# A change to a kernel

A Trainium2 kernel in raw Bass. Each change is traced through the code before it is run; then its result is given, and at the end why.

## The inputs

From the reference program:

~~~python
kernel_name = 'mk_decoder_preln_d1_seqx_r4_f2b62f'
~~~

The reference program's inputs, by name, type and shape:

~~~text
x: float32 [16, 128, 512]
ctx_2048: float32 [16, 128, 512]
mask_BxS2_ik0: int32 [16, 128]
L0_attn_time_maa_x: float32 [1, 1, 512]
L0_attn_time_maa_w: float32 [1, 1, 512]
L0_attn_time_maa_k: float32 [1, 1, 512]
L0_attn_time_maa_v: float32 [1, 1, 512]
L0_attn_time_maa_r: float32 [1, 1, 512]
L0_attn_time_maa_g: float32 [1, 1, 512]
L0_attn_time_maa_w1: float32 [512, 160]
L0_attn_time_maa_w2: float32 [5, 32, 512]
L0_attn_time_decay: float32 [1, 1, 512]
L0_attn_time_decay_w1: float32 [512, 64]
L0_attn_time_decay_w2: float32 [64, 512]
L0_attn_time_faaaa: float32 [8, 64]
L0_attn_W_r: float32 [512, 512]
L0_attn_W_k: float32 [512, 512]
L0_attn_W_v: float32 [512, 512]
L0_attn_W_g: float32 [512, 512]
L0_attn_W_o: float32 [512, 512]
L0_attn_ln_gamma: float32 [512]
L0_attn_ln_beta: float32 [512]
L0_xattn_Wq: float32 [512, 512]
L0_xattn_bq: float32 [512]
L0_xattn_Wk: float32 [512, 512]
L0_xattn_bk: float32 [512]
L0_xattn_Wv: float32 [512, 512]
L0_xattn_bv: float32 [512]
L0_xattn_Wo: float32 [512, 512]
L0_xattn_bo: float32 [512]
L0_xattn_ln_gamma: float32 [512]
L0_xattn_ln_beta: float32 [512]
L0_xattn_residual_scale: float32 []
L0_ffn_w1: float32 [2048, 512]
L0_ffn_b1: float32 [2048]
L0_ffn_w2: float32 [512, 2048]
L0_ffn_b2: float32 [512]
~~~

## The kernel

This version passes the check below. Parts that the changes do not touch are left out, as marked.

~~~python
# ... lines 1 to 3 stand in the diff
from concourse import mybir
F32 = mybir.dt.float32
F32R = mybir.dt.float32r
BF16 = mybir.dt.bfloat16
I32 = mybir.dt.int32
I16 = mybir.dt.int16
ALU = mybir.AluOpType
ACT = mybir.ActivationFunctionType
AX_X = mybir.AxisListType.X
B, T, C = 16, 128, 512
P = 128
NC = C // P
PAIRS = B // 2
# ... lines 17 to 49 left out
def rwkv_parts(nc, a, x_out, persist, space, psum, ctx, late, semaphores):
# ... lines 51 to 63 left out
    S = sb("S", [P, NC, 2 * T])
    y = sb("y", [P, 2, C])
    half = {"r": (sb("xrh", [P, NC, 2 * T], F32R), sb("xrl", [P, NC, 2 * T], F32R))}
# ... lines 67 to 93 left out
    for n in "kvg":
        half[n] = (sb(f"x{n}h", [P, NC, 2 * T], F32R), sb(f"x{n}l", [P, NC, 2 * T], F32R))
# ... lines 96 to 100 left out
    raw_g = space.over("raw_g", [P, NC, C], F32, "S")
    X0, X1 = psum["X0"], psum["X1"]
    X2, L = (psum["S"][:, n:n + 2, :].rearrange("p j c -> p (j c)") for n in (0, 2))
    wload = {n: kept(f"wload_{n}") if n in "kr" else sem(f"wload_{n}") for n in "krvgo"}
    wsplit_hi = sem("wsplit_hi")
    wsplit_lo = sem("wsplit_lo")
# ... lines 107 to 137 left out
    lo_ready = sem("lo_ready")
# ... lines 139 to 145 left out
    g_ready, k_ready, v_ready, r_ready = (sem(f"{n}_ready") for n in "gkvr")
# ... lines 147 to 167 left out
    z_affine = sem("z_affine")
    z_gated = sem("z_gated")
    y_turned = sem("y_turned")
    zh_ready = sem("zh_ready")
    zl_ready = sem("zl_ready")
    o_done = sem("o_done")
    xr_in = sem("xr_in")
    x1_ready = sem("x1_ready")
# ... lines 176 to 186 left out
    diagonal = masks[:, len(LEVELS) - 1:len(LEVELS) + 1, :].rearrange("p n t -> p (n t)")
    z = y[:, :, :].rearrange("p b c -> p (b c)").rearrange("p (k t) -> p k t", k=NC)
    w2_pieces = ((PY[:, :, :].rearrange("p k t -> p (k t)"), 0, 2),
                 (y[:, :, :].rearrange("p b c -> p (b c)"), 2, 4),
                 (S[:, :, :].rearrange("p k t -> p (k t)"), 4, 5))
    stage = {"k": A_flat, "r": K_flat, "v": A_flat, "g": raw_g[:, :, :].rearrange("p k c -> p (k c)"), "o": A_flat}
    split_order = "krvgo"
# ... lines 194 to 199 stand in the diff
    def level_D(i, side):
        return D_all(i).rearrange("p (n two) -> p n two", two=2)[:, :, side]
    def tokens(t, i, side):
        return t.rearrange("p (n two m) -> p n two m", two=2, m=LEVELS[i])[:, :, side, :]
    def head_rows(par):
        return slice(N * par, N * par + N)
    def half_rows(side):
        return slice(HALF * side, HALF * side + HALF)
# ... lines 208 to 217 left out
    def last_projections(p, q):
        return p is None and q == PAIRS - 1
    def last_levels(q, r):
        return q is None and r == PAIRS - 1
    def run(step):
        for s in range(PAIRS + 3):
            step(*(s - d if 0 <= s - d < PAIRS else None for d in range(4)))
    def sync(sp, x, ffn, done):
# ... lines 226 to 240 left out
        def load_part(p, part):
            if p > 0 or part > 0:
                sp.wait_ge(wch_used, 4 * p + part)
            sp.dma_start(wch[:, :], a["wff"][p, :, FF // 4 * part:FF // 4 * (part + 1)]).then_inc(wch_in, 16)
        def step(n, p, q, r):
            if r is not None and r > 0:
                sp.wait_ge(x1_ready, r)
                sp.dma_start(o_v[r - 1], y[:, :, :]).then_inc(x1_out, 16)
            if last_projections(p, q):
# ... lines 250 to 259 left out
                sp.wait_ge(lo_ready, 4 * PAIRS)
# ... lines 261 to 269 left out
            if p is not None:
                if p == 0:
                    sp.wait_ge(w2_lo, 3)
                    sp.dma_start(chunks(stage["g"]), weights_v["g"]).then_inc(wload["g"], 16)
                load_part(p, 0)
                if p == 0:
                    sp.wait_ge(wsplit_lo, 1)
                    sp.dma_start(chunks(stage["v"]), weights_v["v"]).then_inc(wload["v"], 16)
                load_part(p, 1)
            if q == 0:
                sp.wait_ge(wsplit_lo, 3)
                sp.dma_start(chunks(stage["o"]), weights_v["o"]).then_inc(wload["o"], 16)
# ... lines 282 to 288 stand in the diff
        run(step)
        sp.wait_ge(x1_ready, PAIRS)
        sp.dma_start(o_v[PAIRS - 1], y[:, :, :]).then_inc(x1_out, 16)
        x["early"](2)
        sp.wait_ge(x1_out, 16 * PAIRS)
        sp.wait_ge(o_done, PAIRS)
        x["run"](ffn, done)
    def gpsimd(pool, x, ffn):
        def step(n, p, q, r):
            if r is not None:
                pool.wait_ge(y_var, r + 1)
                pool.tensor_tensor(sm[:, 2, :], sm[:, 1, :], mhalf[:, 0:2 * H], ALU.pow).then_inc(y_rstd, 1)
            if n is not None:
                pool.wait_ge(var_eps, n + 1)
                pool.tensor_tensor(rsf[:, :], vef[:, :], mhalf[:, 0:2], ALU.pow).then_inc(rstd, 1)
            if n == 0:
                pool.wait_ge(w2_in, 3 * 16)
                for w in "kr":
                    pool.dma_start(chunks(stage[w]), weights_v[w]).then_inc(wload[w], 16)
            if q == 0:
                pool.wait_ge(wsplit_lo, 5)
                pool.memset(A_flat, 0.0).then_inc(zeroed, 1)
            if last_projections(p, q):
                x["rstd"](0)
            if last_levels(q, r):
                x["rstd"](1)
        pool.wait_ge(mhalf_in, 16)
        run(step)
        x["run"](ffn)
    def scalar(act, x, ffn):
        def split_weight(n):
# ... lines 320 to 322 left out
            act.activation(W[n][0][:, :, :], chunks(stage[n]), ACT.Copy).then_inc(wsplit_hi, 1)
        def abs_sum(p, part):
            act.wait_ge(wch_in, 64 * p + 16 * (part + 1))
            at = 4 * p + part
            act.activation(wch[:, :], wch[:, :], ACT.Abs, accum_out=persist["abs_sum"][:, at:at + 1]).then_inc(wch_used, 1)
        def stack_rows(j, at):
            act.activation(stack[at:at + D_MIX, j, :], a4[D_MIX * j:D_MIX * j + D_MIX, :], ACT.Copy).then_inc(stacked, 1)
        def stack_first(p):
# ... lines 331 to 341 left out
            for quarter in range(4):
                act.activation(a5[0:D_MIX, HALF * quarter:HALF * quarter + HALF],
                               X0[D_MIX * quarter:D_MIX * quarter + D_MIX, C:C + HALF], ACT.Tanh).then_inc(a_tanh, 1)
# ... lines 345 to 347 left out
        def stack_last(p):
            act.wait_ge(a_tanh, 5 * (p + 1))
            for at in (0, 2 * D_MIX):
                act.activation(stack[at:at + D_MIX, 4, :], a5[0:D_MIX, :], ACT.Copy).then_inc(g_stacked, 1)
        def hi(p, j):
# ... lines 353 to 359 left out
            act.activation(half[n][0][:, :, :], xf[(j + 1) % 2][:, :, :], ACT.Copy).then_inc(hi_ready, 1)
        def accept_wide(r, i):
            act.wait_ge(level_half, 2 * (STEPS * r + i + 1))
            if i == STEPS - 1:
                for b in range(2):
                    act.activation(across[:, :, b, :, :], last_level_ps()[half_rows(b), :, :, :], ACT.Copy).then_inc(A_wide, 1)
# ... lines 366 to 368 left out
            for side in range(2):
                rows = slice(HALF * side, HALF * side + m)
                out = within[rows, :, :, :, m:HALF].rearrange("p a b k m -> p (a b k) m")
                got = level_ps(i)[rows, :, :, :, :].rearrange("p a b k m -> p (a b k) m")
                act.activation(out, got, ACT.Copy).then_inc(A_wide, 1)
        def step(n, p, q, r):
            first = p == 0
            f, s_, t_ = p is not None, q is not None, r is not None
            if t_:
                act.wait_ge(bonus_turned, r + 1)
                act.activation(turned_bonus[:, :], X0[:, C:C + 2 * T], ACT.Copy).then_inc(bonus_out, 1)
# ... lines 380 to 388 left out
            if f:
# ... lines 390 to 394 left out
                act.activation(xn_now(), X1[:, :].rearrange("p (g t) -> p g t", t=T), ACT.Copy).then_inc(xnT_ready, 1)
                if first:
                    act.wait_ge(w2_in, 3 * 16)
                    for raw, j0, j1 in w2_pieces:
                        act.activation(w2s[:, j0:j1, :].rearrange("d j c -> d (j c)"), raw[0:MIX_ROWS, 0:C * (j1 - j0)], ACT.Copy).then_inc(w2_hi, 1)
                else:
                    abs_sum(p, 0)
            if s_:
                act.wait_ge(k_done, q + 1)
                if q == 0:
                    act.wait_ge(wsplit_lo, 2)
# ... lines 406 to 408 left out
                act.activation(K[:, q % 2, :], X0[:, :], ACT.Copy).then_inc(k_ready, 1)
            if f:
                stack_first(p)
            if t_:
# ... lines 413 to 424 left out
            if s_:
# ... lines 426 to 428 left out
                act.activation(R[:, :, :].rearrange("p g t -> p (g t)"), X1[:, :], ACT.Copy).then_inc(r_ready, 1)
# ... lines 430 to 436 left out
            if last_projections(p, q):
                act.wait_ge(k_done, PAIRS)
                x["split_weight"]("q")
            if t_:
# ... lines 441 to 444 left out
                act.activation(y[:, :, :].rearrange("p b c -> p (b c)"), X2[:, :], ACT.Copy).then_inc(y_ready, 1)
# ... lines 446 to 451 left out
            if last_projections(p, q):
# ... lines 453 to 472 left out
            if s_:
                act.wait_ge(v_done, q + 1)
                if q > 0:
                    act.wait_ge(y_done, q)
                act.activation(V[:, :, :].rearrange("p b c -> p (b c)"), X0[:, :], ACT.Copy).then_inc(v_ready, 1)
            if t_:
                act.wait_ge(y_turned, r + 1)
# ... lines 480 to 503 stand in the diff
                abs_sum(p, 2)
            if n is not None:
                act.wait_ge(shifted, n + 1)
                for b in range(2):
                    act.activation(xt[:, b, :], xt[:, b, :], ACT.Identity, bias=shf[:, b:b + 1], scale=rsf[:, b:b + 1]).then_inc(xn_ready, 1)
            if f:
                abs_sum(p, 3)
# ... lines 511 to 517 left out
        run(step)
        x["run"](ffn)
    def tensor(pe, x, ffn):
# ... lines 521 to 542 left out
        def channel_major(n, ps, m):
            xh, xl = half[n]
            for k in range(NC):
                mm = product(pe, ps[:, 2 * T * m:2 * T * (m + 1)],
                             (W[n][0][:, k, P * m:P * m + P], W[n][1][:, k, P * m:P * m + P]),
                             (xh[:, k, :], xl[:, k, :]), k == 0, k == NC - 1)
            return mm
# ... lines 550 to 563 left out
        def values(part):
            for h in range(H):
                if part == 0:
# ... lines 567 to 570 left out
                mm = within_rows(part, 0, h, h == 0, h == H - 1)
            if part == 1:
# ... lines 573 to 575 left out
        def level(r, i):
            if i == 0:
                pe.wait_ge(k_ready, r + 1)
                pe.wait_ge(r_ready, r + 1)
            if i == 0:
                pe.wait_ge(ew_ready, NC * (r + 1))
                if r > 0:
                    pe.wait_ge(A_wide, 4 * r)
            elif i == 1:
                if r > 0:
                    pe.wait_ge(x1_ready, r)
            else:
                pe.wait_ge(A_part, 5 * r + i - 1)
            ps = level_ps(i)
            for part in range(2):
                if i > 0:
                    pe.wait_ge(R_up, 12 * r + 2 * i - 1 + part)
                    pe.wait_ge(K_up, 12 * r + 2 * i - 1 + part)
                for k in range(NC // 2 * part, NC // 2 * (part + 1)):
                    for b in range(2):
                        g = 2 * k + b
                        if i == STEPS - 1:
                            for par in range(2):
                                mm = pe.matmul(last_level_ps()[half_rows(b), par, k, :], K[head_rows(par), r % 2, T * g:T * g + HALF],
                                               R[head_rows(par), g, half_rows(1)], start=True, stop=True)
                            continue
                        for side in range(2):
                            for par in range(2):
                                at = T * g + HALF * side
                                mm = pe.matmul(ps[half_rows(side), par, b, k, :], K[head_rows(par), r % 2, at:at + HALF],
                                               right_tokens(par, g, side, i), start=True, stop=True)
                mm.then_inc(level_half, 1)
        def step(n, p, q, r):
            f, s_, t_ = p is not None, q is not None, r is not None
            if t_:
# ... lines 611 to 614 left out
                for k in range(NC):
                    mm = pe.matmul(X0[XD * k:XD * k + XD, C:C + 2 * T], usel[:, k, :], PY[:, k, :], start=True, stop=True)
                mm.then_inc(bonus_turned, 1)
            def first_k():
                if q == 0:
                    pe.wait_ge(wsplit_lo, 1)
                else:
                    pe.wait_ge(g_ready, q)
                pe.wait_ge(lo_ready, 4 * q + 1)
                pe.wait_ge(mix_ready, 5 * q + 3)
                channel_major("k", X0, 0)
            if q == 0:
                first_k()
                channel_major("k", X0, 1)
                channel_major("k", X0, 2)
                channel_major("k", X0, 3).then_inc(k_done, 1)
# ... lines 631 to 641 left out
            if t_:
                level(r, 0)
            if s_ and q > 0:
                channel_major("k", X0, 1)
            if t_:
                level(r, 1)
            if last:
                x["turn_x"](0)
            if t_:
                pe.wait_ge(bonus_out, r + 1)
            if s_ and q > 0:
                channel_major("k", X0, 2)
            if t_:
# ... lines 655 to 659 left out
                level(r, 2)
# ... lines 661 to 663 left out
            if s_ and q > 0:
                channel_major("k", X0, 3).then_inc(k_done, 1)
            if t_:
                level(r, 3)
            if last:
                x["q_chunk"](0, 1)
            if s_:
                if f:
                    pe.wait_ge(xnT_ready, p + 1)
                pe.wait_ge(lo_ready, 4 * (q + 1))
                if q == 0:
                    pe.wait_ge(wsplit_lo, 2)
                channel_major("r", X1, 2)
            if t_:
                level(r, 4)
            if last:
                x["q_chunk"](0, 2)
            if s_:
                channel_major("r", X1, 3)
            if f:
# ... lines 684 to 692 left out
                for k in range(NC):
                    for quarter in range(4):
                        mm = pe.matmul(X0[D_MIX * quarter:D_MIX * quarter + D_MIX, C:C + HALF], w1[:, k, 4 * D_MIX:5 * D_MIX],
                                       xf[0][:, k, HALF * quarter:HALF * quarter + HALF], start=k == 0, stop=k == NC - 1)
                mm.then_inc(a1_done, 1)
            if t_:
                level(r, 5)
            if last:
                x["q_chunk"](0, 3)
            if t_:
                level(r, 6)
            if last:
                x["k_chunk"](0, 0)
            if s_:
                if f:
                    pe.wait_ge(a_tanh, 5 * p + 1)
                channel_major("r", X1, 0)
            if f:
                if p == 0:
                    pe.wait_ge(cload_late, 8 * 16)
                mix(p, 0, X0)
                if s_:
                    channel_major("r", X1, 1).then_inc(r_done, 1)
                pe.wait_ge(mix_ready, 5 * p + 1)
                mix(p, 1, X0)
            if t_:
                pe.wait_ge(diag_ready, r + 1)
                pe.wait_ge(A_wide, 4 * (r + 1))
                pe.wait_ge(v_ready, r + 1)
                values(0).then_inc(y_begun, 1)
            if s_ and not f:
                channel_major("r", X1, 1).then_inc(r_done, 1)
# ... lines 725 to 733 left out
            if t_:
# ... lines 735 to 742 left out
            if f:
                pe.wait_ge(mix_ready, 5 * p + 2)
                mix(p, 2, X0)
            if s_:
                pe.wait_ge(aw_ready, p + 1 if f else q + 1)
                for k in range(NC):
                    for b in range(2):
                        rows = slice(D_DECAY * b, D_DECAY * b + D_DECAY)
                        mm = pe.matmul(L[:, C * b + T * k:C * b + T * k + T], wd2[rows, P * k:P * k + P], aw[q % 2][rows, :], start=True, stop=True)
                mm.then_inc(wd2_done, 1)
                pe.wait_ge(lo_ready, 4 * q + 2)
                if q == 0:
                    pe.wait_ge(wsplit_lo, 3)
                if f:
                    pe.wait_ge(mix_ready, 5 * p + 3)
                else:
                    pe.wait_ge(k_ready, q + 1)
                token_major("v", half["v"], X0, 0)
            if s_:
                token_major("v", half["v"], X0, 1).then_inc(v_done, 1)
            if f:
                if s_:
# ... lines 765 to 770 stand in the diff
                    for b in range(2):
                        mm = turn(X2[:, (2 * k + b) * T:(2 * k + b + 1) * T], y[:, b, P * k:P * k + P])
                mm.then_inc(y_turned, 1)
            if last:
# ... lines 775 to 785 stand in the diff
                pe.wait_ge(mix_ready, 5 * p + 4)
                mix(p, 4, X1)
# ... lines 788 to 801 stand in the diff
        def split_weight(n):
            dve.wait_ge(wsplit_hi, split_order.index(n) + 1)
            dve.tensor_tensor(W[n][1][:, :, :], chunks(stage[n]), W[n][0][:, :, :].bitcast(F32), ALU.subtract).then_inc(wsplit_lo, 1)
        def norm(n):
            dve.wait_ge(x_in, 16 * (n + 1))
            for b in range(2):
                dve.bn_stats(stf[:, b, :], xt[:, b, :]).then_inc(stats, 1)
# ... lines 809 to 817 left out
        def shift(p):
            dve.wait_ge(xnT_ready, p + 1)
            dve.tensor_tensor(eights(xx), xnT[:, :, :, 0:T].rearrange("p k b t -> p (k b) t"), xn_now(), ALU.subtract).then_inc(xx_ready, 1)
# ... lines 821 to 830 left out
        def mix(p, j):
# ... lines 832 to 839 left out
            else:
                dve.wait_ge(hi_ready, 4 * p + j - 2)
                dve.wait_ge(lo_ready, 4 * p + j - 2)
            ps = (X0, X0, X0, X1, X1)[j]
# ... lines 844 to 849 left out
        def lo(p, j):
            dve.wait_ge(hi_ready, 4 * p + j)
            xh, xl = half["wkvgr"[j]]
            dve.tensor_tensor(xl[:, :, :], xf[(j + 1) % 2][:, :, :], xh[:, :, :].bitcast(F32), ALU.subtract).then_inc(lo_ready, 1)
# ... lines 854 to 864 left out
        def level(r, i):
            m = LEVELS[i]
            for part in range(2):
                dve.wait_ge(level_half, 2 * (STEPS * r + i) + part + 1)
                if i == 0:
                    dve.wait_ge(decay_ready, r + 1)
                    dve.wait_ge(rk_ready, r + 1)
                else:
                    dve.wait_ge(R_up, 12 * r + 2 * i)
                    dve.wait_ge(D_up, 5 * r + i)
                    dve.wait_ge(K_up, 12 * r + 2 * i)
                groups = slice(NC * part, NC * (part + 1))
                right = R[:, groups, :].rearrange("p g (n two m) -> p (g n) two m", two=2, m=m)[:, :, 1, :]
                count = NC * T // (2 * m)
                decay = level_D(i, 0)[:, count * part:count * (part + 1)]
                dve.tensor_tensor(right, right, wide(decay.unsqueeze(2), right.shape), ALU.mult).then_inc(R_up, 1)
                left = K[:, r % 2, NC * T * part:NC * T * (part + 1)].rearrange("p (n two m) -> p n two m", two=2, m=m)[:, :, 0, :]
                late = level_D(i, 1)[:, count * part:count * (part + 1)]
                dve.tensor_tensor(left, left, wide(late.unsqueeze(2), left.shape), ALU.mult).then_inc(K_up, 1)
            if i < 5:
                dve.tensor_tensor(D_all(i + 1), level_D(i, 0), level_D(i, 1), ALU.mult).then_inc(D_up, 1)
                if i > 0:
                    dve.wait_ge(A_part, 5 * r + i)
                elif r > 0:
                    dve.wait_ge(y_done, r)
                if i > 0:
                    absorb(i)
                accept(i)
# ... lines 893 to 906 left out
        def lower_stack(p):
            for j in range(4):
                dve.wait_ge(stacked, 8 * p + (1, 3, 4, 5)[j])
                dve.tensor_tensor(stack[D_MIX:2 * D_MIX, j, :], a4[D_MIX * j:D_MIX * j + D_MIX, :], stack[0:D_MIX, j, :].bitcast(F32),
                                  ALU.subtract).then_inc(a_lo, 1)
        def lower_g(p):
            dve.wait_ge(g_stacked, 3 * p + 2)
            dve.tensor_tensor(stack[D_MIX:2 * D_MIX, 4, :], a5[0:D_MIX, :], stack[0:D_MIX, 4, :].bitcast(F32),
                              ALU.subtract).then_inc(g_stacked, 1)
        def y_stats(r):
            dve.wait_ge(y_squared, r + 1)
            dve.tensor_reduce(sm[:, 0, :], ysq.rearrange("p b (h n) -> p (b h) n", n=N), AX_X, ALU.add).then_inc(y_sums, 1)
            dve.wait_ge(y_sums, r + 1)
            dve.tensor_scalar(sm[:, 1, :], sm[:, 0, :], 1.0 / N, EPS_WKV, ALU.mult, ALU.add).then_inc(y_var, 1)
        def y_scale(r):
            dve.wait_ge(y_rstd, r + 1)
# ... lines 923 to 931 stand in the diff
            dve.tensor_reduce(vmean, per_head, AX_X, ALU.add).then_inc(v_sums, 1)
            dve.wait_ge(v_sums, 1)
            dve.tensor_scalar(vmean, vmean, 1.0 / N, None, ALU.mult).then_inc(v_means, 1)
            dve.wait_ge(v_means, 1)
            dve.tensor_tensor(per_head, per_head, wide(vmean.unsqueeze(2), [P, NC * H, N]), ALU.subtract).then_inc(v_centered, 1)
        def prepare():
            dve.wait_ge(cload_late, 8 * 16)
# ... lines 939 to 943 left out
        def step(n, p, q, r):
            first = p == 0
            f, s_, t_ = p is not None, q is not None, r is not None
            closing, last = last_projections(p, q), last_levels(q, r)
            if s_:
                lo(q, 4)
            if f:
                shift(p)
            if t_:
# ... lines 953 to 971 stand in the diff
                    low = slice(2 * D_MIX, 3 * D_MIX + 1)
                    for i, (raw, j0, j1) in enumerate(w2_pieces):
                        dve.wait_ge(w2_hi, i + 1)
                        rows = w2s[low, j0:j1, :].rearrange("d j c -> d (j c)")
                        dve.tensor_tensor(rows, raw[low, 0:C * (j1 - j0)], rows.bitcast(F32), ALU.subtract).then_inc(w2_lo, 1)
                    dve.tensor_scalar(stack[3 * D_MIX:MIX_ROWS, :, :].rearrange("d j t -> d (j t)"),
                                      wide(ident[3 * D_MIX:MIX_ROWS, 0:1], [2, 5 * 2 * T]), 0.0, 1.0, ALU.mult, ALU.add).then_inc(ones_ready, 1)
# ... lines 979 to 981 left out
            if t_:
                level(r, 4)
                place_bonus(r)
                level(r, 5)
# ... lines 986 to 1008 left out
            if t_:
# ... lines 1010 to 1020 left out
            if t_:
# ... lines 1022 to 1026 left out
                x["sum_bias"]()
            if q == 0:
                split_weight("g")
            if q == 0:
                split_weight("o")
            if f:
                mix(p, 3)
# ... lines 1034 to 1041 stand in the diff
            if n is not None:
                norm(n)
            if f:
                lo(p, 2)
            if s_:
                dve.wait_ge(g_tanh, q + 1)
                flat = S[:, :, :].rearrange("p k t -> p (k t)")
                dve.scalar_tensor_tensor(flat, flat, 1.0, X0[:, :], ALU.add, ALU.mult).then_inc(g_ready, 1)
# ... lines 1050 to 1060 left out
            if t_:
# ... lines 1062 to 1064 left out
                dve.tensor_tensor(flat, flat, X2[:, :], ALU.add).then_inc(x1_ready, 1)
# ... lines 1066 to 1069 left out
        run(step)
        x["run"](ffn)
    return {"sync": sync, "gpsimd": gpsimd, "scalar": scalar, "tensor": tensor, "vector": vector}
def cross_parts(nc, a, x_out, persist, space, psum, ctx, semaphores):
# ... lines 1074 to 1127 left out
    PFa, PFb, S = psum["X0"], psum["X1"], psum["S"]
    wload = {n: sem(f"wload_{n}") for n in "qkvo"}
    wsplit_hi = sem("wsplit_hi")
    wsplit_lo = sem("wsplit_lo")
# ... lines 1132 to 1142 left out
    v_ready = sem("v_ready")
# ... lines 1144 to 1167 left out
    def chunks(t):
        return t[:, :, :, :].rearrange("p j k t -> p j (k t)")
    def run_to_last(eng, step):
        for n in range(2, 4):
            step(*(n - s if n >= s else None for s in range(4)))
        with eng.Fori(4, PAIRS) as p:
            step(*(p - s if s else p for s in range(4)))
        step(None, PAIRS - 1, PAIRS - 2, PAIRS - 3)
    def sync(sp):
        def load_weight(n):
            if n in "vo":
                sp.wait_ge(wsplit_lo, split_order.index(n) - 1)
            sp.dma_start(chunks(stage[n]), weights_v[n]).then_inc(wload[n], 16)
# ... lines 1181 to 1211 left out
        def step(n, p, q, r):
            if n is not None:
                if reached(n, 3):
                    early(n)
            if q is not None:
                if isinstance(q, int) and q == 0:
                    load_ternary(0)
                load_ternary(q + 1)
            if r is not None:
                load_residual(r)
                store(r)
        def finish(f, done):
            for n in range(2, 4):
                step(*(n - s if n >= s else None for s in range(4)))
            for semaphore in done:
                sp.sem_clear(semaphore)
            with sp.Fori(4, PAIRS) as p:
                step(*(p - s if s else p for s in range(4)))
            load_ternary(PAIRS - 1)
            load_residual(PAIRS - 3)
            sp.wait_ge(q_ready, NC * PAIRS)
            sp.wait_ge(x_turned, PAIRS)
            sp.wait_ge(cl_ready, PAIRS)
            f["open"]()
            f["rows"]()
            store(PAIRS - 3)
            sp.wait_ge(v_done, PAIRS)
            f["step"](2)
            load_residual(PAIRS - 2)
            for n in range(3, 8):
                f["step"](n)
            store(PAIRS - 2)
            f["step"](8)
            load_residual(PAIRS - 1)
            for n in range(9, 11):
                f["step"](n)
            store(PAIRS - 1)
            for n in range(11, B - 2):
                f["step"](n)
            sp.wait_ge(x2_out, 16 * PAIRS)
            f["rest"](B - 2)
        return {"first": first, "load_weight": load_weight, "constants": constants, "bias_rows": bias_rows, "early": early, "run": finish}
    def gpsimd(pool):
# ... lines 1255 to 1257 left out
        def step(n, p, q, r):
            if r is not None:
                pool.wait_ge(d_var, r + 1)
                pool.tensor_tensor(rsd[:, :], ved[:, :], mhalf[:, 0:2], ALU.pow).then_inc(d_pow, 1)
            if n is not None:
                inverse(n)
        def finish(f):
            run_to_last(pool, step)
            pool.wait_ge(q_ready, NC * PAIRS)
            pool.wait_ge(cl_ready, PAIRS)
            f["open"]()
            f["step"](0)
            step(None, None, PAIRS - 1, PAIRS - 2)
            f["step"](1)
            f["middle"](0)
            f["front"](2)
            f["step"](3)
            step(None, None, None, PAIRS - 1)
            at = 4
            for r, t in ((PAIRS - 2, d), (PAIRS - 1, d_last)):
                f["step"](at)
                pool.wait_ge(d_norm, 2 * (r + 1))
                pool.tensor_tensor(t[:, :, :], t[:, :, :], wide(lng[:, :].unsqueeze(1), [P, 2, C]), ALU.mult).then_inc(d_affine, 1)
                f["step"](at + 1)
                pool.wait_ge(d_affine, 2 * r + 1)
                pool.tensor_tensor(t[:, :, :], t[:, :, :], wide(lnb[:, :].unsqueeze(1), [P, 2, C]), ALU.add).then_inc(d_affine, 1)
                f["step"](at + 2)
                pool.wait_ge(d_affine, 2 * (r + 1))
                pool.wait_ge(xr_in, 16 * (r + 1))
                pool.tensor_tensor(xr[:, :, :], xr[:, :, :], t[:, :, :], ALU.add).then_inc(x2_ready, 1)
                at += 3
            f["rest"](at)
        return {"rstd": inverse, "run": finish}
    def scalar(act):
        def split_weight(n):
            act.wait_ge(wload[n], 16)
            act.activation(W[n][0][:, :, :], chunks(stage[n]), ACT.Copy).then_inc(wsplit_hi, 1)
# ... lines 1295 to 1304 left out
        def high_ctx(p):
# ... lines 1306 to 1308 left out
            act.activation(flat(cs[0]), flat(ct), ACT.Copy).then_inc(ch_ready, 1)
        def high_x(p):
            act.wait_ge(x_turned, p + 1)
            act.activation(flat(xs[0]), PFb[:, :], ACT.Copy).then_inc(xh_ready, 1)
# ... lines 1313 to 1322 left out
        def bias_high():
            act.wait_ge(bias_sum, 1)
            act.activation(bias2[:, :], brow[:, :], ACT.Copy).then_inc(bias_hi, 1)
        def copy_v(p):
# ... lines 1327 to 1329 left out
            act.activation(flat(V), PFa[:, :], ACT.Copy).then_inc(v_ready, 1)
        def copy_delta(r, d=d):
# ... lines 1332 to 1334 left out
            act.activation(d[:, :, :], S[:, 0:2, :], ACT.Copy).then_inc(delta, 1)
        def high_out(q):
# ... lines 1337 to 1339 left out
            act.activation(flat(os_[0]), o[:, :, :, :].rearrange("p k b t -> p (k b t)"), ACT.Copy).then_inc(oh_ready, 1)
# ... lines 1341 to 1344 left out
        def step(n, p, q, r):
            if p is not None and reached(p, 2):
                high_ctx(p)
                high_x(p)
            if r is not None:
                copy_delta(r)
            if q is not None:
                attend(q, 0)
            if r is not None:
                normalize_delta(r)
            if q is not None:
                attend(q, 1)
            if p is not None:
                bias_q(p)
            if n is not None:
                normalize(n)
            if p is not None:
                bias_k(p)
            if q is not None:
                high_out(q)
            if p is not None:
                copy_v(p)
        def finish(f):
            last = PAIRS - 1
            run_to_last(act, step)
            copy_delta(last - 1)
            f["copy_x"](0)
            attend(last, 0)
            attend(last, 1)
            normalize_delta(last - 1)
            f["gelu"](0)
            f["copy_x"](1)
            f["center"](0)
            f["square"](0)
            high_out(last)
            f["gelu"](1)
            f["center"](1)
            f["square"](1)
            copy_delta(last, d_last)
            f["copy_x"](2)
            f["copy_h"](0)
            f["step"](4)
            normalize_delta(last, d_last)
            f["rest"](5)
        return {"split_weight": split_weight, "high_ctx": high_ctx, "high_x": high_x, "bias_q": bias_q, "bias_k": bias_k, "normalize": normalize,
                "bias_high": bias_high, "copy_v": copy_v, "run": finish}
    def tensor(pe):
# ... lines 1392 to 1396 left out
        def channel_major(n, x, ps, m, k):
            xh, xl = x
            return product(pe, ps[:, 2 * T * m:2 * T * (m + 1)],
                           (W[n][0][:, k, P * m:P * m + P], W[n][1][:, k, P * m:P * m + P]),
                           (xh[:, k, :], xl[:, k, :]), k == 0, k == NC - 1)
        def add_row(ps):
            pe.matmul(ps, ones2[:, :], bias2[:, :], start=True, stop=False)
        def project_bv():
            pe.wait_ge(bv_wide, 2)
            pe.wait_ge(wload["o"], 16)
            for k in range(NC):
                mm = pe.matmul(S[0:2 * XD, 3, :], bvw[:, k, :], chunks(stage["o"])[:, k, :], start=k == 0, stop=k == NC - 1)
# ... lines 1409 to 1422 left out
        def project_out(r):
            if isinstance(r, int) and r == 0:
                pe.wait_ge(wsplit_lo, 4)
                pe.wait_ge(bias_lo, 2)
            pe.wait_ge(oh_ready, r + 1)
            for b in range(2):
                add_row(S[:, b, :])
                out_high(S[:, b, :], b)
                if b == 0:
                    pe.wait_ge(ol_ready, r + 1)
                mm = out_low(S[:, b, :], b)
            mm.then_inc(out_done, 1)
        def scores(q, b):
# ... lines 1436 to 1442 left out
            for k in range(NC):
                for j in range(4):
                    rows = slice(XD * j, XD * j + XD)
                    mm = pe.matmul(S[:, j, T * k:T * k + T], K[rows, k, T * b:T * b + T], Q[rows, k, T * b:T * b + T],
                                   start=True, stop=True)
            mm.then_inc(scores_done, 1)
        def weigh(q, b):
            pe.wait_ge(exps, 2 * q + b + 1)
            if b == 0:
                pe.wait_ge(clipped, 2 * q + 2)
                pe.wait_ge(v_ready, q + 1)
            for k in range(NC):
                for j in range(4):
                    channels = slice(P * k + XD * j, P * k + XD * j + XD)
                    pe.matmul(S[XD * j:XD * j + XD, 2 * b, T * k:T * k + T], V[:, b, channels], E[b][:, j, k, :], start=True, stop=True)
            for j in range(4):
                mm = pe.matmul(S[XD * j:XD * j + XD, 2 * b + 1, :], ones_head[:, :], E[b][:, j, :, :].rearrange("p k t -> p (k t)"),
# ... lines 1460 to 1466 left out
        def q_chunk(p, m):
            if m == 0:
                if isinstance(p, int) and p == 0:
                    pe.wait_ge(wsplit_lo, 1)
                pe.wait_ge(xl_ready, p + 1)
                if reached(p, 1):
                    pe.wait_ge(v_ready, p)
            for k in range(NC):
                mm = channel_major("q", xs, PFa, m, k)
            if m == NC - 1:
                mm.then_inc(q_done, 1)
        def k_chunk(p, m):
            if m == 0:
                if isinstance(p, int) and p == 0:
                    pe.wait_ge(wsplit_lo, 2)
                pe.wait_ge(cl_ready, p + 1)
            for k in range(NC):
                mm = channel_major("k", cs, PFb, m, k)
            if m == NC - 1:
                mm.then_inc(k_done, 1)
        def v_rows(p, b):
            if b == 0:
                if isinstance(p, int) and p == 0:
                    pe.wait_ge(wsplit_lo, 3)
                pe.wait_ge(q_ready, NC * (p + 1))
            for k in range(NC):
                mm = token_major("v", cs, PFa[:, C * b:C * b + C], b, k, k == 0)
            if b == 1:
                mm.then_inc(v_done, 1)
# ... lines 1496 to 1502 stand in the diff
            if r is not None:
                project_out(r)
            if f:
# ... lines 1506 to 1511 stand in the diff
            if f:
                q_chunk(p, 1)
                q_chunk(p, 2)
            if b_:
                scores(q, 1)
            if f:
                q_chunk(p, 3)
                k_chunk(p, 0)
                k_chunk(p, 1)
            if b_:
                weigh(q, 0)
            if f:
                k_chunk(p, 2)
                k_chunk(p, 3)
            if b_:
                weigh(q, 1)
# ... lines 1528 to 1536 stand in the diff
            pe.wait_ge(v_ready, PAIRS)
            f["turn_x"](0)
            scores(last, 1)
            pe.wait_ge(ternary, PAIRS)
            f["product"](0)
            weigh(last, 0)
            weigh(last, 1)
            f["turn_x"](1)
            f["product"](1)
            project_out(last)
            pe.wait_ge(o_ready, 2 * PAIRS)
            f["turn_x"](2)
            pe.wait_ge(delta, PAIRS)
            f["rest"](3)
        return {"turn_x": turn_x, "q_chunk": q_chunk, "k_chunk": k_chunk, "v_rows": v_rows, "sum_weights": sum_weights, "project_bv": project_bv,
                "run": finish}
    def vector(dve):
        def absorb(column):
            dve.memset(cspare[:, column:column + 1], 0.0)
        def split_weight(n):
            dve.wait_ge(wsplit_hi, split_order.index(n) + 1)
            dve.tensor_tensor(W[n][1][:, :, :], chunks(stage[n]), W[n][0][:, :, :].bitcast(F32), ALU.subtract).then_inc(wsplit_lo, 1)
# ... lines 1559 to 1571 left out
        def low(p, halves, ps, hi, ready):
            dve.wait_ge(hi, p + 1)
            dve.tensor_tensor(flat(halves[1]), ps, flat(halves[0]).bitcast(F32), ALU.subtract).then_inc(ready, 1)
        def clip(q, b):
# ... lines 1576 to 1579 left out
            dve.tensor_scalar(E[b][:, :, :, :].rearrange("p j k t -> p (j k t)"), S[:, :, :].rearrange("p j n -> p (j n)"),
                                             upper[:, bass.ds(q * 2 + b, 1)], -LIMIT, ALU.min, ALU.max).then_inc(clipped, 1)
        def attended(q, b):
            dve.wait_ge(pv_done, 2 * q + b + 1)
            dve.reciprocal(rec[:, b, :], S[:, 2 * b + 1, :]).then_inc(rec_ready, 1)
# ... lines 1585 to 1588 left out
            dve.tensor_tensor(o[:, :, b, :], S[:, 2 * b, :].rearrange("p (k t) -> p k t", k=NC),
# ... lines 1590 to 1616 left out
        def quantize(p):
# ... lines 1618 to 1620 left out
            dve.scalar_tensor_tensor(wq[:, bass.ds(p, 1), :].rearrange("p o f -> p (o f)"), wch[:, :],
                                                persist["bounds"][:, bass.ds(p, 1)], below[:, :], ALU.is_gt, ALU.subtract).then_inc(ternary, 1)
# ... lines 1623 to 1634 left out
        def step(n, p, q, r):
            if p is not None and reached(p, 2):
                low(p, cs, flat(ct), ch_ready, cl_ready)
                low(p, xs, PFb[:, :], xh_ready, xl_ready)
            if q is not None:
                clip(q, 0)
            if r is not None:
                last_stats(r)
            if n is not None:
                norm(n)
            if r is not None:
                last_norm(r)
            if q is not None:
                clip(q, 1)
            if n is not None:
                norm_shift(n)
            if q is not None:
                first = isinstance(q, int) and q == 0
                quantize(0 if first else q + 1)
                attended(q, 0)
                attended(q, 1)
            if r is not None:
                last_gain(r)
            if q is not None:
                low(q, os_, o[:, :, :, :].rearrange("p k b t -> p (k b t)"), oh_ready, ol_ready)
                if first:
                    quantize(1)
            if r is not None:
                add_last(r)
# ... lines 1664 to 1670 left out
        def sum_bias():
            dve.wait_ge(bv_done, 1)
            dve.tensor_tensor(brow[0:2 * XD, :], brow[0:2 * XD, :], S[0:2 * XD, 3, :], ALU.add).then_inc(bias_sum, 1)
        def lower_bias():
            dve.wait_ge(bias_hi, 1)
            rows = slice(XD, XD + 1)
            dve.tensor_tensor(bias2[rows, :], brow[rows, :], bias2[rows, :].bitcast(F32), ALU.subtract).then_inc(bias_lo, 1)
        def bounds():
            dve.wait_ge(wsum_done, 1)
            ws = persist["wscale"]
            dve.tensor_scalar(ws[:, :], S[:, 2, 0:2], 1.0 / (FF * C), 1e-8, ALU.mult, ALU.max).then_inc(setup, 1)
# ... lines 1682 to 1686 left out
        def rest(f):
            dve.wait_ge(setup, 8)
            last = PAIRS - 1
            run_to_last(dve, step)
# ... lines 1691 to 1708 left out
        return {"clear": wipe, "bounds": bounds, "sum_bias": sum_bias, "lower_bias": lower_bias, "prepare": prepare, "split_weight": split_weight, "norm": norm, "norm_shift": norm_shift,
                "low_ctx": lambda p: low(p, cs, flat(ct), ch_ready, cl_ready), "low_x": lambda p: low(p, xs, PFb[:, :], xh_ready, xl_ready), "run": rest}
    return {"sync": sync, "gpsimd": gpsimd, "scalar": scalar, "tensor": tensor, "vector": vector}, wq
def ffn_parts(nc, a, x_out, persist, space, psum, ctx):
# ... lines 1713 to 1744 left out
    S = psum["S"]
    Hp = psum["F"][:, :, :].rearrange("p j c -> p (j c)")
    TH = S[:, 0:2, :].rearrange("p j c -> p (j c)").bitcast(BF16).rearrange("p (k t) -> p k t", t=T)
    TX = S[:, 2, :].bitcast(BF16).rearrange("p (k t) -> p k t", t=T)
    TX_first = psum["F"][:, 3, :].bitcast(BF16).rearrange("p (k t) -> p k t", t=T)
    O = S[:, 3, :]
# ... lines 1751 to 1784 left out
        def step(f, t, m, b, o):
            if f is not None and f >= 2:
                sp.wait_ge(s_xm, f - 1)
                sp.dma_start(xt[f % 2][:, :], x_v[f]).then_inc(x_in[f % 2], 16)
            if m is not None:
                if m >= 2:
                    sp.wait_ge(s_xb, m - 1)
                sp.dma_start(xr[m % 2][:, :], x_v[m]).then_inc(xr_in[m % 2], 16)
            if o is not None:
                sp.wait_ge(s_out, o + 1)
                sp.dma_start(x_v[o], xo[o % 2][:, :]).then_inc(out_out[o % 2], 16)
# ... lines 1796 to 1801 left out
    def gpsimd(pool):
        def front(f):
# ... lines 1804 to 1813 left out
            for i in range(3):
# ... lines 1815 to 1819 left out
                if i < 2:
                    pool.wait_ge(s_piece, 3 * f + i + 1)
                    pool.tensor_tensor(pr[:, i + 1:i + 2], pr[:, i:i + 1], pc[:, 3 * i:3 * i + 1], ALU.subtract).then_inc(s_pres, 1)
# ... lines 1823 to 1831 left out
        def step(f, t, m, b, o):
            if f is not None:
                front(f)
            if m is not None:
                middle(m)
        def open_early():
# ... lines 1838 to 1843 left out
            pool.tensor_tensor(b1r[0][:, :], b1c[:, :], b1p[0][:, :], ALU.subtract).then_inc(s_b1, 1)
# ... lines 1845 to 1847 left out
            pool.tensor_tensor(b1r[1][:, :], b1r[0][:, :], b1p[1][:, :], ALU.subtract).then_inc(s_b1, 1)
# ... lines 1849 to 1854 left out
    def scalar(act):
# ... lines 1856 to 1859 left out
        def copy_x(t):
            act.wait_ge(s_x_turned, t + 1)
            act.wait_ge(s_p_turned, t + 1)
            act.activation(xqT[t % 2][:, 0:NC, :], turned(t)[:, 0:NC, :].bitcast(I16), ACT.Copy, bias=-OFFSET).then_inc(s_xT_ready, 1)
            act.activation(xqT[t % 2][:, NC, :], turned(t)[:, NC, :], ACT.Copy).then_inc(s_pT_ready, 1)
        def center(m):
            act.wait_ge(s_gelu, m + 1)
            act.activation(s2[m % 2][:, 1:2], s2[m % 2][:, 0:1], ACT.Copy, scale=-1.0 / FF).then_inc(s_mean, 1)
# ... lines 1868 to 1871 left out
        def copy_h(b):
# ... lines 1873 to 1875 left out
            act.activation(hqT[b % 2][:, :, :], TH[:, :, :].bitcast(I16), ACT.Copy, bias=-OFFSET).then_inc(s_hT_ready, 1)
# ... lines 1877 to 1879 left out
        def step(f, t, m, b, o):
            if m is not None:
                gelu(m)
            if t is not None:
                copy_x(t)
            if m is not None:
                center(m)
            if b is not None:
                copy_h(b)
            if m is not None:
                square(m)
# ... lines 1891 to 1894 left out
    def tensor(pe):
# ... lines 1896 to 1915 left out
        def product(t):
# ... lines 1917 to 1922 left out
            for n in range(FF // C):
                cols = slice(C * n, C * n + C)
                for k in range(NC):
                    pe.matmul(Hp[:, cols], xqT[t % 2][:, k, :], w1q[:, k, cols], start=k == 0, stop=False)
            for n in range(FF // C):
                rows = slice(XD * n, XD * n + XD)
                mm = pe.matmul(Hp[:, C * n:C * n + C], xqT[t % 2][rows, NC, :], w1b[rows, :], start=False, stop=True)
            mm.then_inc(s_h_done, 1)
        def out(b, part):
            if part == 0:
# ... lines 1933 to 1935 left out
            for k in range(NF // 2 * part, NF // 2 * (part + 1)):
                mm = pe.matmul(O[:, :], hqT[b % 2][:, k, :], w2q[:, k, :], start=k == 0, stop=k == NF - 1)
            if part == 1:
                mm.then_inc(s_o_done, 1)
        def step(f, t, m, b, o):
            if b is not None:
                turn_h(b)
            if t is not None:
                product(t)
            if b is not None:
                out(b, 0)
            if f is not None:
                turn_x(f)
            if b is not None:
                out(b, 1)
# ... lines 1951 to 1954 left out
    def vector(dve):
        def front(f):
# ... lines 1957 to 1964 left out
            dve.tensor_scalar(x[:, :], x[:, :], mv[:, 0:1], None, ALU.subtract).then_inc(s_xc, 1)
# ... lines 1966 to 2016 left out
        def step(f, t, m, b, o):
            if o is not None:
                output(o)
            if f is not None:
                front(f)
                front_inverse(f)
            if m is not None:
                middle(m)
                middle_variance(m)
            if f is not None:
                front_scale(f)
            if m is not None:
                middle_scale(m)
# ... lines 2030 to 2044 left out
def decoder_layer(nc, a, out):
# ... lines 2046 to 2048 left out
    with ExitStack() as ctx:
        projections = ctx.enter_context(nc.psum_tensor("P4", [P, 4, C], F32))
        psum = {"F": projections, "S": ctx.enter_context(nc.psum_tensor("S4", [P, 4, C], F32))}
        for n, at in (("X0", 0), ("X1", 2)):
# ... lines 2053 to 2074 left out
def kernel(**inputs):
    import concourse.bacc as bacc
    from concourse.bass_utils import run_bass_kernel_spmd
# ... lines 2078 to 2084 left out
    for i, m in enumerate(LEVELS[:-1]):
# ... lines 2086 to 2128 left out
~~~

## The check

Each version is built for the chip and then run in the instruction-level simulator with its race detector on. The run must end, and the outputs must be finite and agree with the reference within bounds. A version can fail by a data race, a semaphore race, a deadlock, NaN or inf, wrong values, a read of memory that it has not written, or a refusal by the build. The simulator fills memory that was never written with NaN and refuses most reads of bytes that still belong to an earlier tile.

## Change 1, to the kernel above

~~~diff
--- before.py
+++ after.py
@@ -1,3 +1,4 @@
+import functools
 from contextlib import ExitStack
 import numpy as np
 import concourse.bass as bass
@@ -194,6 +195,10 @@
     STEPS = len(LEVELS)
     def chunks(t):
         return t.rearrange("p (k c) -> p k c", k=NC)
+    def z_parts(r):
+        return [slice(0, NC)] if r < PAIRS - 2 else [slice(0, NC // 2), slice(NC // 2, NC)]
+    def z_count(r):
+        return sum(len(z_parts(n)) for n in range(r))
     def D_all(i):
         at = 2 * NC * T * (i % 2)
         return D[:, at:at + (2 * NC * T >> i)]
@@ -282,7 +287,7 @@
             if p is not None:
                 load_part(p, 2)
             if r is not None:
-                sp.wait_ge(zl_ready, r + 1)
+                sp.wait_ge(zl_ready, z_count(r + 1))
                 sp.dma_start(y[:, :, :], x_v[r]).then_inc(xr_in, 16)
             if p is not None:
                 load_part(p, 3)
@@ -480,24 +485,25 @@
                 if r == 0:
                     act.wait_ge(setup, 5)
                 else:
-                    act.wait_ge(zl_ready, r)
+                    act.wait_ge(zl_ready, z_count(r))
                 for k in range(NC):
                     act.activation(z[:, k, :], X2[:, 2 * T * k:2 * T * (k + 1)], ACT.Identity,
                                    bias=beta[:, k:k + 1], scale=gamma[:, k:k + 1]).then_inc(z_affine, 1)
             if last_projections(p, q):
                 x["normalize"](0)
             if t_:
-                act.wait_ge(z_gated, r + 1)
                 act.wait_ge(r_done, min(r + 2, PAIRS))
                 if r > 0:
                     act.wait_ge(o_done, r)
-                act.activation(half["r"][0][:, :, :], z, ACT.Copy).then_inc(zh_ready, 1)
+                for n, chunks in enumerate(z_parts(r)):
+                    act.wait_ge(z_gated, z_count(r) + n + 1)
+                    act.activation(half["r"][0][:, chunks, :], z[:, chunks, :], ACT.Copy).then_inc(zh_ready, 1)
             if f:
                 hi(p, 2)
             if s_:
                 act.wait_ge(g_done, q + 1)
                 if q > 0:
-                    act.wait_ge(z_gated, q)
+                    act.wait_ge(z_gated, z_count(q))
                 act.activation(S[:, :, :].rearrange("p k t -> p (k t)"), X0[:, :], ACT.Tanh, scale=0.5).then_inc(g_tanh, 1)
             if f:
                 hi(p, 3)
@@ -765,6 +771,14 @@
                     pe.wait_ge(r_ready, q + 1)
                     pe.wait_ge(rk_ready, q + 1)
                 mix(p, 3, X1)
+            def first_g():
+                pe.wait_ge(lo_ready, 4 * q + 3)
+                if q == 0:
+                    pe.wait_ge(wsplit_lo, 4)
+                pe.wait_ge(v_ready, q + 1)
+                channel_major("g", X0, 0)
+            if last_projections(p, q):
+                first_g()
             if t_:
                 pe.wait_ge(y_scaled, r + 1)
                 for k in range(NC):
@@ -775,11 +789,9 @@
                 x["v_rows"](0, 1)
                 x["turn_x"](1)
             if s_:
-                pe.wait_ge(lo_ready, 4 * q + 3)
-                if q == 0:
-                    pe.wait_ge(wsplit_lo, 4)
-                pe.wait_ge(v_ready, q + 1)
-                for m in range(NC):
+                if not last_projections(p, q):
+                    first_g()
+                for m in range(1, NC):
                     mm = channel_major("g", X0, m)
                 mm.then_inc(g_done, 1)
             if f:
@@ -788,14 +800,13 @@
             if t_:
                 if r == 0:
                     pe.wait_ge(wsplit_lo, 5)
-                pe.wait_ge(zl_ready, r + 1)
+                pe.wait_ge(zl_ready, z_count(r + 1))
                 for b in range(2):
                     mm = token_major("o", half["r"], X2, b)
                 mm.then_inc(o_done, 1)
         pe.wait_ge(ident_in, 16)
         run(step)
-        pe.wait_ge(x1_ready, PAIRS)
-        x["run"](ffn)
+        x["run"](ffn, lambda: pe.wait_ge(x1_ready, PAIRS))
     def vector(dve, x, ffn):
         def absorb(column):
             dve.memset(spare[:, column:column + 1], 0.0)
@@ -923,9 +934,14 @@
             dve.wait_ge(y_ready, r + 1)
             dve.tensor_tensor(by_head(y), by_head(y), wide(sm[:, 2, :].unsqueeze(2), heads), ALU.mult).then_inc(y_scaled, 1)
         def z_gate(r):
-            dve.wait_ge(z_affine, NC * (r + 1))
             dve.wait_ge(g_ready, r + 1)
-            dve.tensor_tensor(z, z, S[:, :, :], ALU.mult).then_inc(z_gated, 1)
+            for chunks in z_parts(r):
+                dve.wait_ge(z_affine, NC * r + chunks.stop)
+                dve.tensor_tensor(z[:, chunks, :], z[:, chunks, :], S[:, chunks, :], ALU.mult).then_inc(z_gated, 1)
+        def z_low(r):
+            for n, chunks in enumerate(z_parts(r)):
+                dve.wait_ge(zh_ready, z_count(r) + n + 1)
+                dve.tensor_tensor(half["r"][1][:, chunks, :], z[:, chunks, :], half["r"][0][:, chunks, :].bitcast(F32), ALU.subtract).then_inc(zl_ready, 1)
         def center_v():
             per_head = stage["v"].rearrange("p (g n) -> p g n", n=N)
             dve.wait_ge(wload["v"], 16)
@@ -953,19 +969,19 @@
                 if r == 0:
                     dve.wait_ge(zeroed, 2)
                 level(r, 0)
+            if t_:
+                level(r, 1)
+            if last:
+                x["low_x"](0)
+            if t_:
+                level(r, 2)
+                level(r, 3)
             if closing:
                 dve.wait_ge(m_done, 5 * PAIRS)
                 dve.wait_ge(wch_used, 4 * PAIRS)
                 x["clear"]()
             if last:
                 x["low_ctx"](0)
-            if t_:
-                level(r, 1)
-            if last:
-                x["low_x"](0)
-            if t_:
-                level(r, 2)
-                level(r, 3)
             if f:
                 maa_x(p)
                 if first:
@@ -1034,8 +1050,7 @@
                 xf_sum(p, 3)
             if t_:
                 z_gate(r)
-                dve.wait_ge(zh_ready, r + 1)
-                dve.tensor_tensor(half["r"][1][:, :, :], z, half["r"][0][:, :, :].bitcast(F32), ALU.subtract).then_inc(zl_ready, 1)
+                z_low(r)
             if last:
                 x["low_x"](1)
                 x["low_ctx"](1)
@@ -1496,7 +1511,7 @@
         def sum_weights():
             pe.wait_ge(setup, 3)
             pe.matmul(S[:, 2, 0:2], ones[:, :], wsum[:, :], start=True, stop=True).then_inc(wsum_done, 1)
-        def step(n, p, q, r):
+        def step(scores_free, n, p, q, r):
             f, b_ = p is not None, q is not None
             if f and reached(p, 2):
                 turn_x(p)
@@ -1506,6 +1521,7 @@
                 q_chunk(p, 0)
             if b_:
                 if isinstance(q, int) and q == 0:
+                    scores_free()
                     pe.wait_ge(setup, 4)
                     pe.wait_ge(bias_sum, 1)
                 scores(q, 0)
@@ -1528,9 +1544,9 @@
             if f:
                 v_rows(p, 0)
                 v_rows(p, 1)
-        def finish(f):
+        def finish(f, scores_free):
             last = PAIRS - 1
-            run_to_last(pe, step)
+            run_to_last(pe, functools.partial(step, scores_free))
             project_out(last - 1)
             scores(last, 0)
             pe.wait_ge(k_ready, NC * PAIRS)
~~~

### Trace

1. The hunks in order.
   - Import of `functools`.
   - New `z_parts` and `z_count`: one slice, or two for r = 6, 7.
   - SP waits `zl_ready` at `z_count(r + 1)` before loading the residual into `y`.
   - ACT: the `zl_ready` wait is recounted, and the `half["r"][0]` copy becomes a loop `for n, chunks in enumerate(z_parts(r))`. The `z_gated` wait before the tanh into `S` is recounted.
   - PE: `first_g` is split out and comes earlier when closing (X0); the `zl_ready` wait is recounted. The `x1_ready` wait moves into a callback.
   - DVE: `z_gate` and `z_low` go by parts (`z`, `S`, `half["r"]`). `x["clear"]()` and `low_ctx(0)` move after level 3.
   - Cross part PE: `scores_free` is passed with `functools.partial`.

2. Counts. PAIRS is 8. `z_parts` gives one slice for r = 0..5 and two for r = 6, 7. `z_count(0)` = 0, `z_count(1)` = 1, `z_count(6)` = 6, `z_count(7)` = 8, `z_count(8)` = 10. SP at r = 7 waits for 10, and DVE increments `zl_ready` 6 + 2 + 2 = 10 times. The counts agree.

3. The z chain by parts. ACT increments `z_affine` once per k, NC = 4 per pair. `z_gate` waits `NC * r + chunks.stop`: at r = 6 that is 26 then 28, so chunks 0..1 and then 2..3 exist. ACT waits `z_gated` at `z_count(6) + n + 1` = 7, then 8. `z_low` waits `zh_ready` at 7, then 8. Is any part read before it is written? Each wait names the increment that covers its slice, so the z data is ordered.

4. Tanh into `S`. ACT waits `z_gated` at `z_count(q)`. For q = 7 that is 8, both parts of r = 6, so every gate reading the old `S` is done. It closes.

5. PE `first_g`. At q = 7, r = 6 it writes `X0` columns 0..255 after `lo_ready`, 31, and `v_ready`, 8. The `v_ready` wait shows that ACT has finished reading V's X0. In between, PE turns `y` into X2, which is another region. `x["v_rows"](0, 1)` would touch X0, but it is under `last` (q is None), not under closing. No overlap appears.

6. Cross part PE. `scores_free()` runs before `scores(0, 0)`, which writes S. Before it in that step come `turn_x(p)` (its body is left out) and `q_chunk` into PFa. X2 lies in S banks 0 and 1, which DVE reads before `x1_ready`. The printed writes before the callback do not go to S, and `project_out` needs r, which is None on that trip. `partial(step, scores_free)` matches the new first parameter. It closes on the printed lines.

7. DVE's moved `clear` and `low_ctx`. Closing is q = 7 with r = 6, last is r = 7. `clear` keeps its own waits, `m_done` and `wch_used`, 32. What it writes is left out; it now comes later on the same engine, and levels 1 to 3 do not wait on a printed semaphore of it. No failure follows from the printed lines.

8. Names in the ACT loop. The loop stands directly in ACT's `def step(n, p, q, r)`, under `if t_:`. Its target is `n`, the parameter that holds the pair whose normalization this step does. Is `n` read after the loop in that function? Yes, a few lines later, after `hi(p, 3)` and `abs_sum(p, 2)`:
   `if n is not None:` / `act.wait_ge(shifted, n + 1)` / `act.activation(xt[:, b, :], xt[:, b, :], ACT.Identity, bias=shf[:, b:b + 1], scale=rsf[:, b:b + 1]).then_inc(xn_ready, 1)`.
   No line between rebinds it. The loops in `z_low` and `z_count` have their own scope and are harmless. The name `chunks` also turns local to the step; no printed line of that step calls it as a function.

9. Trips by hand. `run` gives step s the arguments n = s, p = s − 1, q = s − 2, r = s − 3.
   - s = 0..2: r is None, the loop does not run, and n stays 0, 1, 2.
   - s = 3: r = 0 and `enumerate` leaves n = 0. The wait becomes `shifted >= 1` where 4 was needed. Pair 0 raised it to 1 long before, so the wait passes at once.
   - s = 7: r = 4, n = 0 again instead of 7.
   - s = 8: n was None and becomes 0, so two additional activations on `xt` run. At s = 9 and 10 (r = 6, 7) n ends as 1, and the wait is 2.

10. Does another wait order ACT after pair 3's statistics at s = 3? DVE runs `norm(3)` after `z_low(0)`: it waits `x_in` at 64, then reads `xt` with `bn_stats`. Then `vef` is made, Pool waits `var_eps` at 4 and writes `rsf`, and only after that is the shift `shf` formed, which raises `shifted` to 4. Among ACT's preceding waits in the step are `z_gated` 1, which DVE raises before `norm(3)`; `g_done`, from PE; the `hi(p, 3)` waits (left out, with `mix(p, 3)` also before `norm(3)` on DVE); and `wch_in`, from a DMA. The printed ones do not lie behind `shifted` = 4. The Trainium skill's architecture page says that engines run in parallel and are synchronized only through semaphores, so nothing printed holds ACT back.

11. Accesses in conflict at s = 3. ACT reads and writes `xt[:, b, :]` while DVE's `bn_stats` reads the same bytes for pair 3. ACT also reads `rsf`, which Pool writes with `pow`, and `shf`, which is rewritten for pair 3. The two sides are unordered whichever comes first in time.

12. Other ways it might show. The values would be wrong too, since a stale shift and scale would be applied. `xn_ready` gets its increments early and six more at the end, but always from ACT in its own order, so no wait loses an increment and a hang does not follow. At s = 8 the additional activations rewrite `xt` after its use. All of these come later than, or behind, the conflict of step 11.

13. Forecast. The counts, the z split and the moved PE work hold on the printed lines. The rebinding of `n` removes the real `shifted` wait from the fourth pair onward, which is certain on every schedule. The race detector should meet unordered accesses to `xt`, `rsf` or `shf` at s = 3, before any comparison of outputs. Wrong values rank second.

Verdict before the run: it fails with a data race (chance of passing: 3 in 100).

### Result

The version failed with a data race.

~~~text
RaceCondition: Single-core race (core 0)
WRITE(xt_96) without proper synchronization with prior op READ(xt_96) which is DVE instruction #155, but this WRITE is only synchronized with DVE instructions through #153.
Prior Instruction I-9776 : DVE BNStats wait:S[r_x_in]>=64 out=[dt.float32@stf_84_set:[[12, 128], [1, 6]]] in=[dt.float32@xt_96_set:[[1024, 128], [1, 512]]]  update:S[r_stats]++1
Current Instruction I-1271 : ACT Activation wait:S[r_shifted]>=1 out=[dt.float32@xt_96_set:[[1024, 128], [1, 512]]] in=[dt.float32@xt_96_set:[[1024, 128], [1, 512]], dt.float32@shift_r_88_set:[[2, 128], [1, 1]], dt.float32@rsf_87_set:[[2, 128], [1, 1]], 0] func=ActivationFunctionType.Identity  update:S[r_xn_ready]++1
~~~

## Trying a fix

Steps 8 to 11 found this fault. The ACT write waits `r_shifted` at 1 instead of 4 and meets DVE's `BNStats`, whose own wait is `r_x_in` at 64, on `xt_96`. A repair must keep `n` intact; renaming both loop targets in `step` also leaves `chunks` a function.

~~~diff
--- before.py
+++ after.py
@@ -496,7 +496,7 @@
                 if r > 0:
                     act.wait_ge(o_done, r)
-                for n, chunks in enumerate(z_parts(r)):
-                    act.wait_ge(z_gated, z_count(r) + n + 1)
-                    act.activation(half["r"][0][:, chunks, :], z[:, chunks, :], ACT.Copy).then_inc(zh_ready, 1)
+                for z_index, z_span in enumerate(z_parts(r)):
+                    act.wait_ge(z_gated, z_count(r) + z_index + 1)
+                    act.activation(half["r"][0][:, z_span, :], z[:, z_span, :], ACT.Copy).then_inc(zh_ready, 1)
             if f:
                 hi(p, 2)
~~~

With `n` untouched, ACT waits `shifted` at 4 in the fourth step, and the two additional activations on each of the last three trips vanish. The split, its slices and the counts up to `z_count(8)` = 10 stay. The patch adds no wait and no memory. The remaining risk is a second fault that the early race hid, in the moved `clear`, `first_g` or `scores_free`; the printed waits cover them, so passing is likely. Chance of passing: 90 in 100.

The patched version passed the check.

The run confirms that keeping `n` removes the race and that the split, the counts and the moved work pass together; no hunk was tested alone, and the patched version was not run on a chip. The patch cures the fault and gives up no overlap and no part of the change. "the printed waits cover them" guesses at left-out lines: the body of `x["clear"]()` is not printed. No other printed loop needs mending; those in `z_gate` and `z_low` have their own scope.

## Why change 1 failed

The rule that decides the case comes from the language of the code: the target of a Python `for` statement is a local of its function and outlives the loop. Before the change no printed line of that step rebinds `n`, so it reached `act.wait_ge(shifted, n + 1)` unaltered.

A chip could be harmed too: the architecture page of the Trainium skill calls unsynchronized access to the same memory a real hazard. The input could be overwritten before its statistics are taken, or normalized with another pair's `rsf` and `shf` (not run).

The trace in hindsight. The forecast was right, in the kind of failure and in the place. Steps 8 to 11 decided it, and they hold.

One sentence of step 12 goes further than the printed lines: that at s = 8 the additional activations "rewrite `xt` after its use" rests on left-out lines. Its six additional increments are right: two activations on each of the trips s = 8, 9 and 10.

Step 6 places `turn_x(p)` before the callback, but the call stands under `reached(p, 2)` and `p` is 1 on that trip. By its name that guard keeps the call out; its body is left out. Steps 6 and 7 rested on left-out bodies. The patched version keeps those moves and passes, so the simulator found no fault in them.

To carry over. When a change adds a loop inside a long step function, check whether its target names are used elsewhere in that same function, be they parameters, other locals or names of an enclosing scope. Recompute the later waits and conditions with the value that the loop leaves.
